# A change to a kernel

A Trainium2 kernel in Tile. Each change is traced through the code before it is run; then its result is given, and at the end why.

## The inputs

From the reference program:

~~~python
kernel_name = 'mk_gnn_ffn_d1_gnn_r8_1ae234'
~~~

The reference program's inputs, by name, type and shape:

~~~text
x: float32 [6250, 512]
src: int32 [100000]
dst: int32 [100000]
edge_attr_8: float32 [100000, 8]
L0_gnn_Wq: float32 [512, 512]
L0_gnn_bq: float32 [512]
L0_gnn_Wk: float32 [512, 512]
L0_gnn_bk: float32 [512]
L0_gnn_Wv: float32 [512, 512]
L0_gnn_bv: float32 [512]
L0_gnn_Wo: float32 [512, 512]
L0_gnn_bo: float32 [512]
L0_ffn_Wa: float32 [3, 160, 160]
L0_ffn_ba: float32 [3, 160]
L0_ffn_Ws: float32 [3, 160, 160]
L0_ffn_bs: float32 [3, 160]
~~~

## The kernel

This version passes the check below. Parts that the changes do not touch are left out, as marked.

~~~python
import math
from contextlib import ExitStack
import concourse.bass as bass
import concourse.tile as tile
from concourse import mybir
from concourse.ap import dram_disjoint_views
from concourse._compat import with_exitstack
F32 = mybir.dt.float32
I32 = mybir.dt.int32
BF16 = mybir.dt.bfloat16
AF = mybir.ActivationFunctionType
OP = mybir.AluOpType
AX = mybir.AxisListType
ET = mybir.EngineType
PSUM = bass.MemoryType.PSUM
DRAM = bass.MemoryType.DRAM
P = 128
NEG = -1e30
FLOOR = -1e29
EPS = 1e-5
LOB = 17
OFF = 2048
LOM = (1 << LOB) - 1
ROW = 9
GB = 4
TK = 512
LA = 2
CAP = [34] + [25, 24, 23, 22, 21, 21, 20, 20, 20, 19, 19, 19] + [18] * 5 + [17] * 4 + [16] * 5 \
    + [15] * 5 + [14] * 4 + [13] * 4 + [12] * 3 + [11] * 3 + [10, 9, 8]
PART = 12
CG = 16
# ... lines 32 to 35 left out
):
    nc = tc.nc
    N, D = x.shape
    E = src.shape[0]
    H = edge_attr.shape[1]
    DK = D // H
    KC = D // P
    GE = Wa.shape[1]
    assert D == 512 and H == 8 and GE == 160
    NB = -(-N // P)
    NP = NB * P
    CE = -(-E // P)
    REM = E - (P - 1) * CE
    LO = 1024
    NK = P * LO
    assert 0 < REM <= CE and CE + NB <= LO and NB <= 64 and P * CE < LOM and NP + OFF < (1 << 14)
    assert len(CAP) == NB and N > (NB - 1) * P
    SCALE = 1.0 / math.sqrt(DK)
    PARTS = ((0, 112), (112, P - 1))
    LASTR = N - (NB - 1) * P
    const = ctx.enter_context(tc.tile_pool(name="const", bufs=1))
    dram = ctx.enter_context(tc.tile_pool(name="dram", bufs=1, space=DRAM))
    def ctile(shape, name, dt=F32, pool=const):
        return pool.tile(shape, dt, tag=name, name=name)
# ... lines 60 to 66 left out
    nc.vector.tensor_copy(part, part_i)
    ident = ctile([P, P], "ident")
    nc.vector.tensor_scalar(ident, iota, part, None, op0=OP.is_equal)
    eps = ctile([P, 1], "eps")
    nc.vector.memset(eps, EPS)
# ... lines 72 to 81 left out
    def on_all(a, start, n):
        return bass.AP(tensor=a.tensor, offset=a.offset + start, ap=[[0, P], [1, n]])
    def gather(dst_t, table, idx):
        nc.gpsimd.indirect_dma_start(
            out=dst_t, out_offset=None, in_=table,
            in_offset=bass.IndirectOffsetOnAxis(ap=idx, axis=0))
    ow = ctx.enter_context(tc.tile_pool(name="ow", bufs=1))
# ... lines 89 to 102 left out
    def zeros(shape, name):
        t = ctile(shape, name, pool=ow)
        nc.gpsimd.memset(t, 0.0)
        return t
    w0 = zeros([8, (NC4 + 1) * P], "w0")
    w2 = zeros([P, NC4 + 1, 2 * NC4], "w2")
    b0 = ctile([P, NC4 + 1], "b0", pool=ow)
    b1 = ctile([P, NC4 + 1], "b1", pool=ow)
    b2 = ctile([P, NC4, 2], "b2", pool=ow)
    w1mm = [ctile([P, P], f"w1mm{s}", pool=ow) for s in range(2)]
# ... lines 113 to 119 left out
    def sort_rows(a, o, l):
        pat = "p (h w l) -> p h w l"
        av, ov = a.rearrange(pat, w=2, l=l), o.rearrange(pat, w=2, l=l)
        nc.vector.tensor_tensor(ov[:, :, 0, :], av[:, :, 0, :], av[:, :, 1, :], op=OP.min)
        nc.vector.tensor_tensor(ov[:, :, 1, :], av[:, :, 0, :], av[:, :, 1, :], op=OP.max)
    def flip_rows(a, o, m):
        av, ov = a.rearrange("p (h m) -> p h m", m=m), o.rearrange("p (h m) -> p h m", m=m)
        h = m // 2
        nc.vector.tensor_tensor(ov[:, :, :h], av[:, :, :h], av[:, :, m - 1:h - 1:-1], op=OP.min)
        nc.vector.tensor_tensor(ov[:, :, h:], av[:, :, h:], av[:, :, h - 1::-1], op=OP.max)
    def sort_all(bufs, nh, nl, sgn, alt, psum, tick):
# ... lines 131 to 135 left out
        def steps(v, todo):
            nonlocal cur
            for i, (f, l) in enumerate(todo):
                f(v[cur], v[1 - cur], l)
                cur = 1 - cur
                tick(len(todo) - 1 - i)
        def falling(n):
            return [(sort_rows, 1 << j) for j in range(n - 1, -1, -1)]
        nlb = nl.bit_length() - 1
        steps(lv, [st_ for k in range(1, nlb + 1)
                   for st_ in [(flip_rows, 1 << k)] + falling(k - 1)])
        for d in range(1, nh.bit_length()):
            for j0 in range(0, nj, 4):
                j1 = min(j0 + 4, nj)
                pt = psum.tile([P, 4 * P], F32, tag="st", name="st")
                for j in range(j0, j1):
                    nc.tensor.transpose(pt[:, (j - j0) * nh:(j - j0 + 1) * nh],
                                        lv[cur][:, j * P:(j + 1) * P], ident[:nh, :nh])
                nc.vector.tensor_tensor(
                    hv[1 - cur][:, j0 * nh:j1 * nh].rearrange("p (j h) -> p j h", h=nh),
# ... lines 156 to 159 left out
            for j0 in range(0, nj, 4):
                j1 = min(j0 + 4, nj)
                pt = psum.tile([P, 4 * P], F32, tag="st", name="st")
                for j in range(j0, j1):
                    nc.tensor.transpose(pt[:nh, (j - j0) * P:(j - j0 + 1) * P],
                                        hv[cur][:, j * nh:(j + 1) * nh], ident)
                nc.vector.tensor_copy(lv[1 - cur][:, j0 * P:j1 * P], pt[:nh, :(j1 - j0) * P])
            cur = 1 - cur
            steps(lv, falling(nlb))
        return lv[cur]
    with tc.tile_pool(name="sort", bufs=1, side="right") as sp, \
            tc.tile_pool(name="node", bufs=1, side="right") as wp, \
            tc.tile_pool(name="node2", bufs=2, side="right") as np2, \
            tc.tile_pool(name="sps", bufs=2, space=PSUM) as sps, \
            tc.tile_pool(name="nps", bufs=2, space=PSUM) as nps, \
# ... lines 175 to 190 left out
        nc.vector.tensor_scalar(twice, part, float(P - 1), float(CE - REM), op0=OP.is_equal,
                                op1=OP.mult)
        nc.vector.tensor_scalar(num_i, num_i, twice, None, op0=OP.subtract)
        nc.vector.tensor_scalar(col_i, col_i, twice, float(NP + OFF), op0=OP.is_lt, op1=OP.mult)
        nc.vector.tensor_scalar(ki[:, CE:], src_i[:, CE:], float(OFF), None, op0=OP.add)
# ... lines 196 to 213 left out
        SG = 7
        NG = -(-NB // SG)
# ... lines 216 to 220 left out
        def nrows(b):
            return min(P, N - b * P)
        def load_x(b):
            xts[b] = np2.tile([P, D], F32, tag="xt", name="xt", bufs=3 * SG)
            nc.sync.dma_start(xts[b][:nrows(b)], x[b * P:b * P + nrows(b)])
# ... lines 226 to 232 left out
        def load_row(row):
            t = np2.tile([65, D], F32, tag="row", name="row", bufs=2)
            nc.gpsimd.memset(t, 0.0)
            for i in S3:
                nc.sync.dma_start(t[i:i + 1], row.rearrange("(o n) -> o n", o=1))
            return t
        def split(o, t, n):
            m = S3[2] + n
            nc.vector.memset(o, 0.0)
            h = np2.tile([66, D], BF16, tag="half", name="half", bufs=2)
            nc.vector.tensor_copy(h[:m], t)
            nc.vector.tensor_copy(o[0:n], h[0:n])
            nc.vector.tensor_tensor(t, t, h[:m], op=OP.subtract)
            h = np2.tile([66, D], BF16, tag="half", name="half", bufs=2)
            nc.vector.tensor_copy(h[:m], t)
            nc.vector.tensor_copy(o[32:32 + n], h[32:32 + n])
            nc.vector.tensor_tensor(t, t, h[:m], op=OP.subtract)
            nc.vector.tensor_copy(o[64:64 + n], t[64:64 + n])
        split(bk3, load_row(bk), 1)
        for b in range(SG, 2 * SG):
            load_x(b)
        def stats(b):
            r = nrows(b)
            jk = np2.tile([P, D], F32, tag="jk", name="jk", bufs=1)
            nc.scalar.activation(jk[:r], xts[b][:r], AF.Copy, scale=-1.0 / D,
                                 accum_out=mean[:r, b:b + 1])
            jk = np2.tile([P, D], F32, tag="jk", name="jk", bufs=1)
            nc.scalar.activation(jk[:r], xts[b][:r], AF.Square, bias=mean[:r, b:b + 1], scale=1.0,
                                 accum_out=rstd[:r, b:b + 1])
        def group_sd(g):
            g0, g1 = g * SG, min(g * SG + SG, NB)
            nc.scalar.activation(rstd[:, g0:g1], rstd[:, g0:g1], AF.Sqrt, bias=eps, scale=1.0 / D)
        def group_rstd(g):
            g0, g1 = g * SG, min(g * SG + SG, NB)
            nc.vector.reciprocal(rstd[:, g0:g1], rstd[:, g0:g1])
            nc.vector.tensor_tensor(shft[:, g0:g1], mean[:, g0:g1], rstd[:, g0:g1], op=OP.mult)
        def norm(b):
            r = nrows(b)
            xn = np2.tile([P, D], F32, tag="xn", name="xn", bufs=4)
            xt = xts.pop(b)
            nc.sync.dma_start(xx_d[b * P:b * P + r, :D], xt[:r])
            nc.scalar.activation(xn[:r], xt[:r], AF.Identity, bias=shft[:r, b:b + 1],
                                 scale=rstd[:r, b:b + 1])
            nc.sync.dma_start(xx_d[b * P:b * P + r, D:], xn[:r])
            return xn
        def turn(b, xn):
            r = nrows(b)
            pt = nps.tile([P, KC, P], F32, tag="tr", name="tr")
            for c in range(KC):
                nc.tensor.transpose(pt[:, c, :r], xn[:r, c * P:(c + 1) * P], ident[:r, :r])
            xnT = np2.tile([P, KC, P], F32, tag="xnT", name="xnT", bufs=3)
            nc.scalar.copy(xnT[:, :, :r], pt[:, :, :r])
            return xnT
        def node_work():
# ... lines 287 to 294 left out
            for b in range(NB):
# ... lines 296 to 299 left out
                kvt = np2.tile([P, 2 * D], F32, tag="kvt", name="kvt", bufs=6)
                for i, nm_ in enumerate("kv"):
                    pm = nps.tile([P, D], F32, tag="mm", name="pm", bufs=4)
# ... lines 303 to 307 left out
                    if i == 0:
                        nc.tensor.matmul(pm[:r], ones3[:, :r], bk3, start=False, stop=True)
                        yield
                    nc.scalar.copy(kvt[:r, i * D:(i + 1) * D], pm[:r])
                nc.sync.dma_start(kv_d[b * P:b * P + r], kvt[:r])
                del xnT[b]
                if b + 3 < NB:
                    xn[b + 3] = norm(b + 3)
                for _ in range(3 if seen < b + 2 * SG else 1):
                    if seen < NB:
                        stats(seen)
# ... lines 319 to 324 left out
                if b == 3:
                    group_rstd(1)
                elif (b + 6) % SG == 0 and 2 <= (b + 6) // SG < NG:
                    group_rstd((b + 6) // SG)
                yield
        CB = 196
        eg_cm = tc.tile_pool(name="edge", bufs=2, side="right")
# ... lines 332 to 335 left out
        def load_edges(c0):
            c1 = min(c0 + CB, CE)
            bt = eg.tile([P, CB, H], F32, tag="bt", name="bt")
            dt_ = eg.tile([P, CB], I32, tag="dt", name="dt")
# ... lines 340 to 346 left out
            if last:
# ... lines 348 to 350 left out
                nc.sync.dma_start(dt_[P - 1:, :last], dst[r0:r0 + last].rearrange(
                    "(p c) -> p c", p=1))
            return bt, dt_, c0, c1
        def load_step(s, w):
            wn = eg.tile([P, 2, GE], F32, tag="wn", name="wn")
            nc.sync.dma_start(wn[:, 0, :], w[1, :P, :])
            nc.sync.dma_start(wn[:R2, 1, :], w[1, P:, :])
            return wn
        rows = []
        def other_work():
# ... lines 361 to 365 left out
            yield
            chunks = list(range(0, CE, CB))
            cur = load_edges(chunks[0])
            for i in range(6):
                yield
            for i in range(len(chunks)):
                nxt = load_edges(chunks[i + 1]) if i + 1 < len(chunks) else None
                for _ in range(5):
                    yield
                bt, dt_, c0, c1 = cur
                R = eg.tile([P, CB, ROW], F32, tag="R", name="R")
# ... lines 377 to 393 left out
            for i in S3:
                nc.gpsimd.tensor_copy(bv3[:, :, i], bvc)
                nc.gpsimd.memset(one3[:, i + 1:i + 2], 1.0)
            wns = [load_step(s, w) for s, w in enumerate((Wa, Ws))]
            for s, (w, b_) in enumerate(((Wa, ba), (Ws, bs))):
                for p_ in range(2):
                    c = 2 * s + p_
                    cl = slice(c * R2, (c + 1) * R2)
                    with nc.allow_non_contiguous_dma(reason="a few columns of small matrices"):
# ... lines 403 to 410 left out
                        nc.sync.dma_start(w2[cl, NC4, 2 * c:2 * c + 2], wc[P:])
                        for l, bt in ((0, b0), (1, b1)):
                            bc = b_[l].rearrange("(p n) -> p n", n=1)
                            nc.sync.dma_start(bt[:, c:c + 1], bc[:P])
                            nc.sync.dma_start(bt[cl, NC4:], bc[P:])
                        nc.sync.dma_start(b2[:, c, :], on_all(b_, 2 * GE + 100, 2))
                    yield
            for _ in range(6):
                yield
            pb = nps.tile([P, D], F32, tag="tr", name="pb")
            for c in range(KC):
                nc.tensor.matmul(pb[:66], bv3[:, c, :], wo[:, c, :], start=(c == 0), stop=False)
            nc.tensor.matmul(pb[:66], one3, bor, start=False, stop=True)
            bot = ctile([66, D], "bot", pool=wp)
            nc.scalar.copy(bot, pb[:66])
            rows.extend([(bq3, bqt, 1), (bo3, bot, 2)])
            yield
            for s, wn in enumerate(wns):
                pt = [nps.tile([P, D], F32, tag="tr", name="ptw") for _ in range(2)]
                for ic, (i0, ni) in enumerate(((0, P), (P, R2))):
                    nc.tensor.transpose(pt[ic][:ni, :P], wn[:, 0, i0:i0 + ni], ident)
                    nc.tensor.transpose(pt[ic][:ni, P:GE], wn[:R2, 1, i0:i0 + ni], ident[:R2, :R2])
                nc.scalar.copy(w1mm[s], pt[0][:, :P])
                for p_ in range(2):
# ... lines 435 to 445 left out
        def work(units):
            count[1] += units
            while count[1] >= 1:
                count[1] -= 1
                next(nodes, None)
        def tick(left):
            count[0] += 1
            if count[0] > 12 and left > 1:
                work(2.2 if left < 11 else 1.7)
            if count[0] % 3 == 0:
                next(others, None)
# ... lines 457 to 461 left out
        gp = ctx2.enter_context(tc.tile_pool(name="gr", bufs=7, side="right"))
# ... lines 463 to 466 left out
        dg = ctile([P, P], "dg", pool=sp)
        nc.vector.tensor_scalar(dg, ident, F0, None, op0=OP.mult)
        ones = ctile([P, P], "ones", pool=sp)
        nc.gpsimd.memset(ones, 1.0)
        pF = sps.tile([P, 4 * P], F32, tag="st", name="pF")
        nc.tensor.matmul(pF[:, :P], ones, dg, start=True, stop=True)
        Fr = ctile([P, P], "Fr", pool=sp)
        nc.vector.tensor_copy(Fr, pF[:, :P])
# ... lines 475 to 481 left out
        for c0 in range(0, NB, SG):
            n = min(SG, NB - c0)
            cmp = gp.tile([P, SG, P], F32, tag="gr", name="cmp")
# ... lines 485 to 492 left out
        for b in range(NB):
            gr = gp.tile([P, LO], F32, tag="gr", name="gr")
# ... lines 495 to 501 left out
        pP = sps.tile([P, 4 * P], F32, tag="st", name="pP")
        nc.tensor.transpose(pP[:64, :P], Pn, ident)
        nc.tensor.transpose(pP[:NB, P:P + 1], Pn[0:1, 1:NB + 1], ident[0:1, 0:1])
        PT = ctile([64, P + 1], "PT", pool=sp)
        nc.vector.tensor_copy(PT[:, :P], pP[:64, :P])
        nc.vector.tensor_copy(PT[:NB, P:], pP[:NB, P:P + 1])
        dgT = ctile([64, P], "dgT", pool=sp)
        nc.vector.tensor_tensor(dgT[:NB], PT[:NB, 1:], PT[:NB, :P], op=OP.subtract)
        nc.vector.tensor_scalar(dgT[:NB], dgT[:NB], -1.0, None, op0=OP.add)
        dgT_i = ctile([64, P], "dgT_i", I32, pool=sp)
# ... lines 512 to 519 left out
        pT = sps.tile([P, 4 * P], F32, tag="st", name="pT")
        nc.tensor.transpose(pT[:, :64], srt2, ident[:64, :64])
        pk_i = ctile([P, 64], "pk_i", I32, pool=sp)
        nc.vector.tensor_copy(pk_i, pT[:, :64])
# ... lines 524 to 541 left out
    with nc.allow_non_contiguous_dma(reason="columns of a small table"):
        over = nc.values_load(over_i[0:1, 0:1], min_val=0, max_val=1,
                              skip_runtime_bounds_check_because="it is the result of a comparison")
    main = dict(reuse_waits="tile")
    ap_ = ctx.enter_context(tc.tile_pool(name="ap", bufs=2, **main))
    kvp = ctx.enter_context(tc.tile_pool(name="kvp", bufs=11, **main))
    o2 = ctx.enter_context(tc.tile_pool(name="o2", bufs=1, **main))
    ops = ctx.enter_context(tc.tile_pool(name="ops", bufs=2, space=PSUM, **main))
    def decode(kg, first, C, f0, t, nbuf, ids=None):
        kgi = kg.bitcast(I32)
        fl = ap_.tile([P, first + C], I32, tag="fl" + t, name="fl", bufs=min(nbuf, 2))
        nc.vector.tensor_scalar(fl, kgi, LOB, None, op0=OP.logical_shift_right)
        if ids is not None:
            nc.vector.tensor_copy(f0, fl[:, 0:1])
            nc.vector.tensor_scalar(ids, fl[:, 0:1], float(-OFF), None, op0=OP.add)
        neg = ap_.tile([P, C], F32, tag="neg" + t, name="neg", bufs=nbuf)
        nc.vector.tensor_scalar(neg, fl[:, first:], f0, NEG, op0=OP.not_equal, op1=OP.mult)
        eid = ap_.tile([P, C], I32, tag="eid" + t, name="eid", bufs=nbuf)
        nc.vector.tensor_scalar(eid, kgi[:, first:], LOM, None, op0=OP.bitwise_and)
        return neg, eid
    turn_ = [0, 0]
    assert CG * H <= P
    pp = ops.tile([P, 4 * P], F32, tag="pp", name="pp", bufs=1)
    def softmax(lg, rec, neg, m0, den0):
        n = lg.shape[1]
        nc.vector.scalar_tensor_tensor(lg, lg, SCALE, rec[:, :, 1:], op0=OP.mult, op1=OP.add)
        nc.vector.tensor_tensor(lg, lg, neg[:, :, None].to_broadcast([P, n, H]), op=OP.add)
        m = ap_.tile([P, H], F32, tag="m", name="m", bufs=3)
        nc.vector.tensor_reduce(m, lg.rearrange("p c h -> p h c"), AX.X, OP.max)
        if m0 is None:
            nc.vector.tensor_scalar(m, m, FLOOR, None, op0=OP.max)
        else:
            nc.vector.tensor_tensor(m, m, m0, op=OP.max)
        nc.vector.tensor_tensor(lg, lg, m[:, None, :].to_broadcast([P, n, H]), op=OP.subtract)
        nc.scalar.activation(lg, lg, AF.Exp)
        turn_[1] ^= 1
        p_ps = pp[:, (2 + turn_[1]) * P:(2 + turn_[1]) * P + n * H].rearrange(
            "p (c h) -> p c h", h=H)
        nc.scalar.copy(p_ps, lg)
        den = ap_.tile([P, H], F32, tag="den", name="den", bufs=3)
        nc.vector.tensor_reduce(den, lg.rearrange("p c h -> p h c"), AX.X, OP.add)
        cor = None
        if m0 is not None:
            cor = ap_.tile([P, H], F32, tag="cor", name="cor")
            nc.vector.tensor_tensor(cor, m0, m, op=OP.subtract)
            nc.scalar.activation(cor, cor, AF.Exp)
            nc.vector.tensor_tensor(den0, den0, cor, op=OP.mult)
            nc.vector.tensor_tensor(den, den, den0, op=OP.add)
        return m, den, cor, p_ps
    def heads(t):
        return t.rearrange("p (h d) -> p h d", h=H)
    def add_to(y, p_y, cor):
        nc.vector.tensor_tensor(y, y, cor[:, :, None].to_broadcast([P, H, DK]), op=OP.mult)
        nc.vector.tensor_tensor(y, y, heads(p_y), op=OP.add)
    def divide(y, sums, den):
        turn_[0] ^= 1
        some = some3[turn_[0]]
        nc.vector.tensor_scalar(some[:, 0:65:32], den[:, 0:1].to_broadcast([P, 3]), 0.5, None,
                                op0=OP.is_gt)
        nc.vector.tensor_scalar(den, den, 0.5, None, op0=OP.max)
        nc.vector.reciprocal(den, den)
        nc.vector.tensor_tensor(
            y, sums, den[:, :, None].to_broadcast([P, H, DK]), op=OP.mult)
        return some, pp[:66, turn_[0] * P:(1 + turn_[0]) * P]
    def scatter(dst_t, src_t, idx, rows):
        nc.gpsimd.indirect_dma_start(
            out=dst_t, out_offset=bass.IndirectOffsetOnAxis(ap=idx[:rows], axis=0),
            in_=src_t[:rows], in_offset=None)
    def project(xg, s_):
        pt = ops.tile([P, KC, P], F32, tag="tr", name="tr", bufs=1)
        for c in range(KC):
            nc.tensor.transpose(pt[:, c, :], xg[:, D + c * P:D + (c + 1) * P], ident)
        xT = o2.tile([P, KC, P], F32, tag="xT", name="xT", bufs=2)
        nc.scalar.copy(xT, pt)
        yield
        q = s_["q"] = ops.tile([P, D], F32, tag="q", name="q")
        for c in range(KC):
            nc.tensor.matmul(q, xT[:, c, :], wq[:, c, :], start=(c == 0), stop=False)
        nc.tensor.matmul(q, ones3, bq3, start=False, stop=True)
    def dots(kvt, n, q, dot, s):
        k = kvt[:, :n, :D]
        nc.vector.tensor_tensor(k, k, q[:, None, :].to_broadcast([P, n, D]), op=OP.mult)
        nc.vector.tensor_reduce(
            dot[:, s:s + n, :], k.rearrange("p s (h d) -> p s h d", h=H), AX.X, OP.add)
    def weigh(kvt, n, p, p_ps, s, on_act):
        v = kvt[:, :n, D:].rearrange("p s (h d) -> p s h d", h=H)
        if on_act:
            for i in range(n):
                for h in range(H):
                    nc.scalar.mul(v[:, i, h], v[:, i, h], p[:, s + i, h:h + 1])
        else:
            nc.vector.tensor_tensor(
                v, v, p_ps[:, s:s + n, :, None].to_broadcast([P, n, H, DK]), op=OP.mult)
    def attend_out(y, some, xg, x1, mv):
        pt = ops.tile([P, KC, P], F32, tag="tr", name="tr", bufs=1)
        yf = y.rearrange("p h d -> p (h d)")
        for c in range(KC):
            nc.tensor.transpose(pt[:, c, :], yf[:, c * P:(c + 1) * P], ident)
        nc.tensor.transpose(some[1], some[0], ident)
        yT = o2.tile([P, KC, P], F32, tag="xT", name="yT", bufs=2)
        nc.scalar.copy(yT, pt)
        sT = o2.tile([66, P], BF16, tag="sT", name="sT", bufs=2)
        nc.scalar.copy(sT, some[1])
        yield
        pm = ops.tile([P, D], F32, tag="mm", name="pm2")
        for c in range(KC):
            nc.tensor.matmul(pm, yT[:, c, :], wo[:, c, :], start=(c == 0), stop=False)
        nc.tensor.matmul(pm, sT, bo3, start=False, stop=True)
        yield
        yield
        nc.vector.tensor_tensor(x1, pm, xg[:, :D], op=OP.add)
        st = o2.tile([P, 6], F32, tag="st", name="st", bufs=2)
        nc.vector.bn_stats(st, x1)
        nc.vector.bn_aggr(mv, st)
    def alu(x1, mv, n):
        sd = o2.tile([P, GB], F32, tag="sd", name="sd", bufs=2)
        nc.scalar.activation(sd[:, :n], mv[:, :n, 1], AF.Sqrt, bias=eps, scale=1.0)
        yield
        nc.vector.reciprocal(sd[:, :n], sd[:, :n])
        nb_ = o2.tile([P, GB], F32, tag="nb", name="nb", bufs=2)
        nc.vector.scalar_tensor_tensor(nb_[:, :n], mv[:, :n, 0], -1.0, sd[:, :n],
                                       op0=OP.mult, op1=OP.mult)
        s1 = o2.tile([P, GB], F32, tag="s1", name="s1", bufs=2)
        nc.vector.tensor_scalar(s1[:, :n], sd[:, :n], 1.0, None, op0=OP.add)
        xn = o2.tile([P, GB, P], F32, tag="xn", name="xn")
        for j in range(n):
            nc.vector.tensor_scalar(
                xn[:, j], x1[:, j, :P], mv[:, j, 0:1], sd[:, j:j + 1], op0=OP.subtract, op1=OP.mult)
            nc.scalar.activation(x1[:, j], x1[:, j], AF.Identity, bias=nb_[:, j:j + 1],
                                 scale=s1[:, j:j + 1])
        ntok = n * P
        yield
        sc = o2.tile([P, GB, 4 * 16], F32, tag="sc", name="sc")
# ... lines 675 to 677 left out
        nm = o2.tile([P, GB, 4], F32, tag="nm", name="nm")
        nc.vector.tensor_reduce(
            nm[:, :n], sc[:, :n].rearrange("p j (q k) -> p j q k", q=4), AX.X, OP.max)
        nz = o2.tile([P, GB, 4], F32, tag="nz", name="nz")
        nc.vector.tensor_scalar(nz[:, :n], nm[:, :n], 0.0, None, op0=OP.is_gt)
        nc.vector.tensor_scalar(nm[:, :n], nm[:, :n], -1.0, 16.0, op0=OP.mult, op1=OP.add)
        ft = o2.tile([P, GB, 2, 4], F32, tag="ft", name="ft")
# ... lines 685 to 690 left out
        pf = ops.tile([P, D], F32, tag="tr", name="pf", bufs=1)
        for j in range(n):
            nc.tensor.transpose(
                pf[:8, j * P:(j + 1) * P], ft[:, j].rearrange("p a f -> p (a f)"), ident)
        yield
        fT = o2.tile([8, GB * P], F32, tag="fT", name="fT")
        nc.vector.tensor_copy(fT[:, :ntok], pf[:8, :ntok])
        yf = o2.tile([8, GB * P], F32, tag="yf", name="yf")
        yield
        for t0 in range(0, ntok, TK):
            t1 = min(t0 + TK, ntok)
            nt = t1 - t0
            h1 = o2.tile([P, NC4 + 1, TK], F32, tag="h1", name="h1")
            for c in range(NC4 + 1):
                pm = ops.tile([P, D], F32, tag="mm", name="pm3")
                nc.tensor.matmul(pm[:, :nt], w0[:, c * P:(c + 1) * P], fT[:, t0:t1],
                                 start=True, stop=True)
                nc.scalar.activation(h1[:, c, :nt], pm[:, :nt], AF.Relu,
                                     bias=b0[:, c:c + 1], scale=1.0)
                if c % 2:
                    yield
            yield
            h2 = o2.tile([P, NC4 + 1, TK], F32, tag="h2", name="h2")
            for c in range(NC4 + 1):
                if c < NC4:
                    terms = [(w1mm[c // 2], c), (w1lm[c], NC4)]
                else:
                    terms = [(w1ml[k], k) for k in range(NC4)] + [(w1ll, NC4)]
                pm = ops.tile([P, D], F32, tag="mm", name="pm4")
                for i, (w, k) in enumerate(terms):
                    nc.tensor.matmul(pm[:, :nt], w, h1[:, k, :nt],
                                     start=(i == 0), stop=(i == len(terms) - 1))
                nc.scalar.activation(h2[:, c, :nt], pm[:, :nt], AF.Relu,
                                     bias=b1[:, c:c + 1], scale=1.0)
                if c % 2:
                    yield
            yield
            p3 = ops.tile([P, D], F32, tag="mm", name="p3")[:8]
            for c in range(NC4 + 1):
                nc.tensor.matmul(p3[:, :nt], w2[:, c, :], h2[:, c, :nt],
                                 start=(c == 0), stop=(c == NC4))
            yield
            nc.vector.tensor_copy(yf[:, t0:t1], p3[:, :nt])
        py = ops.tile([P, D], F32, tag="mm", name="py")[:, :GB * 8].rearrange(
            "p (j s k) -> p j s k", s=2, k=4)
        for j in range(n):
            nc.tensor.transpose(py[:, j].rearrange("p s k -> p (s k)"),
                                yf[:, j * P:(j + 1) * P], ident[:8, :8])
        yield
        fl = o2.tile([P, GB, 3], F32, tag="fl2", name="fl")
        nc.vector.tensor_scalar(fl[:, :n], xn[:, :n, 0:3], 0.5, None, op0=OP.is_gt)
        md = o2.tile([P, GB, 2], F32, tag="md", name="md")
        nc.vector.tensor_tensor(
            md[:, :n], fl[:, :n, 1:3], fl[:, :n, 0:1].to_broadcast([P, n, 2]), op=OP.mult)
        na = o2.tile([P, GB], F32, tag="na", name="na")
        nc.vector.tensor_scalar(na[:, :n], fl[:, :n, 1], -1.0, 1.0, op0=OP.mult, op1=OP.add)
        nc.vector.tensor_tensor(md[:, :n, 1], md[:, :n, 1], na[:, :n], op=OP.mult)
        ac = o2.tile([P, GB], F32, tag="ac", name="ac")
        nc.vector.tensor_tensor(ac[:, :n], md[:, :n, 0], md[:, :n, 1], op=OP.add)
        ys = o2.tile([P, GB, 2, 4], F32, tag="ys", name="ys")
# ... lines 751 to 756 left out
        yr = o2.tile([P, GB, 2, 2], F32, tag="yr", name="yr")
        nc.vector.tensor_tensor(
            yr[:, :n].rearrange("p j a k -> p j (a k)"), ys[:, :n, 0], ys[:, :n, 1], op=OP.add)
        de = o2.tile([P, GB, 33], F32, tag="de", name="de")
        nc.vector.scalar_tensor_tensor(
            de[:, :n, 32], yr[:, :n, 1, 1], 0.5, ac[:, :n], op0=OP.is_gt, op1=OP.mult)
        dg = o2.tile([P, GB, 2], F32, tag="dg", name="dg")
# ... lines 764 to 776 left out
    views = dram_disjoint_views(out, NB)
    st = {}
    def fetch_keys(b):
        C = CAP[b]
        t, nbuf = ("0", 1) if b == 0 else ("", LA + 3)
        kg = ap_.tile([P, C + 1], F32, tag="kg" + t, name="kg", bufs=min(nbuf, 3))
        gather(kg, words, pos_i[:, b:b + 1])
        st[b] = dict(kg=kg)
    def read_keys(b):
        C = CAP[b]
        t, nbuf = ("0", 1) if b == 0 else ("", LA + 3)
        f0 = ap_.tile([P, 1], F32, tag="f0", name="f0")
        neg, eid = decode(st[b]["kg"], 1, C, f0, t, nbuf, ids=nid[:, b:b + 1])
        rec = ap_.tile([P, C, ROW], F32, tag="rec" + t, name="rec", bufs=min(nbuf, LA + 2))
        st[b].update(neg=neg, rec=rec, eid=eid, left=list(range(C)))
    def fetch_rec(b, n):
        s_ = st[b]
        for s in s_["left"][:n]:
            gather(s_["rec"][:, s, :], rec_d, s_["eid"][:, s:s + 1])
        s_["left"] = s_["left"][n:]
    ends = {}
    def fetch_nodes(b):
        if b - 4 in ends:
            run(ends.pop(b - 4))
        xg = ap_.tile([P, 2 * D], F32, tag="xg", name="xg", bufs=4)
        gather(xg, xx_d, nid[:, b:b + 1])
        st[b]["xg"] = xg
    going = []
    alus = []
    groups = {}
    def pump(more=False):
        for g in list(going) + alus[:1] + (alus[:1] if more else []):
            if next(g, True):
                for l in (going, alus):
                    if g in l:
                        l.remove(g)
    def run(g):
        while alus and g in alus and g is not alus[0]:
            run(alus[0])
        for _ in g:
            pass
        for l in (going, alus):
            if g in l:
                l.remove(g)
    def group_end(g, n):
        x1, mv, _ = groups[g]
        for _ in alu(x1, mv, n):
            yield
        for _ in range(4):
            yield
        for j in range(n):
            yield
            scatter(views[g + j], x1[:, j], nid[:, g + j:g + j + 1],
                    LASTR if g + j == NB - 1 else P)
    first = (NB - 2) % GB or GB
    heads_of = [0] + list(range(first, NB - 2, GB)) + [NB - 2]
    head = {b: max(g for g in heads_of if g <= b) for b in range(NB)}
    def start_group(g):
        i = heads_of.index(g)
        if i > 1 and heads_of[i - 2] in groups:
            run(groups.pop(heads_of[i - 2])[2])
        groups[g] = [o2.tile([P, GB, D], F32, tag="x1", name="x1", bufs=2),
                     o2.tile([P, GB, 2], F32, tag="mv", name="mv", bufs=2), None]
    def part_end(b, i, parts, p_y, cor, den):
        yield
        s_ = st[b]
        if i:
            y = s_["y"]
            nc.vector.tensor_tensor(y, y, cor[:, :, None].to_broadcast([P, H, DK]), op=OP.mult)
        yield
        yield
        if i:
            nc.vector.tensor_tensor(y, y, heads(p_y), op=OP.add)
        else:
            y = s_["y"] = o2.tile([P, H, DK], F32, tag="y", name="y", bufs=2)
            if parts > 1:
                nc.scalar.copy(y, heads(p_y))
        if i < parts - 1:
            return
        some = divide(y, y if i else heads(p_y), den)
        yield
        g = head[b]
        if g == b:
            start_group(g)
        x1, mv, _ = groups[g]
        for _ in attend_out(y, some, s_["xg"], x1[:, b - g], mv[:, b - g]):
            yield
        del st[b]
        if b == NB - 1 or head[b + 1] != g:
            groups[g][2] = group_end(g, b - g + 1)
            alus.append(groups[g][2])
    with tc.manual_schedule(engines={ET.PE, ET.Activation, ET.DVE, ET.Pool}):
        for b in range(LA + 2):
            fetch_keys(b)
            read_keys(b)
            if 0 < b <= LA:
                fetch_rec(b - 1, P)
        fetch_nodes(0)
        run(project(st[0]["xg"], st[0]))
        for b in range(NB):
            C = CAP[b]
            s_ = st[b]
            rec, q = s_["rec"], s_["q"]
            ahead = b + LA if b + LA < NB else None
            parts = -(-C // PART)
            m = den = None
            for i in range(parts):
                s0, s1 = C * i // parts, C * (i + 1) // parts
                n_ = s1 - s0
                dot = ap_.tile([P, n_, H], F32, tag="dot", name="dot", bufs=2)
                kvs = []
                for s in range(s0, s1, 2):
                    n = min(2, s1 - s)
                    kvt = kvp.tile([P, 2, 2 * D], F32, tag="kv", name="kv")
                    for k in range(n):
                        gather(kvt[:, k, :], kv_d, rec[:, s + k, 0:1].bitcast(I32))
                    kvs.append((kvt, n, s - s0))
                    if ahead is not None:
                        fetch_rec(ahead, 2)
                    if s == s0 and i == 0:
                        if b + LA + 2 < NB:
                            fetch_keys(b + LA + 2)
                        if b + 1 < NB:
                            fetch_nodes(b + 1)
                    pump(b > NB - 12)
                    if s == s0 and i == parts - 1 and b + 1 < NB:
                        pj = project(st[b + 1]["xg"], st[b + 1])
                        going.append(pj)
                    dots(kvt, n, q, dot, s - s0)
                    if s == s0 + 2 and i == parts - 1 and b + LA + 2 < NB:
                        read_keys(b + LA + 2)
                if i == parts - 1 and ahead is not None:
                    fetch_rec(ahead, P)
                m, den, cor, p_ps = softmax(dot, rec[:, s0:s1], s_["neg"][:, s0:s1], m, den)
                p_y = ops.tile([P, D], F32, tag="p_y", name="p_y")
                for k, (kvt, n, s) in enumerate(kvs):
                    weigh(kvt, n, dot, p_ps, s, k % 4 == 1)
                    for j in range(n):
                        nc.tensor.matmul(p_y, ident, kvt[:, j, D:], start=(s + j == 0),
                                         stop=(s + j == n_ - 1))
                ends[b] = part_end(b, i, parts, p_y, cor, den)
                going.append(ends[b])
            if b + 1 < NB:
                run(pj)
        while going or alus:
            pump()
    def general(b, rows):
        pc = o2.tile([P, 1], I32, tag="g_pc", name="pc")
        with nc.allow_non_contiguous_dma(reason="a column of a small table"):
            nc.sync.dma_start(pc, pos_d.rearrange("(b p) -> p b", p=P)[:, b])
        k0 = o2.tile([P, 1], F32, tag="g_k0", name="k0")
        gather(k0, words, pc)
        f_i = o2.tile([P, 1], I32, tag="g_f", name="f_i")
        nc.vector.tensor_scalar(f_i, k0.bitcast(I32), LOB, None, op0=OP.logical_shift_right)
        f0 = o2.tile([P, 1], F32, tag="g_f0", name="f0")
        nc.vector.tensor_copy(f0, f_i)
        ids = o2.tile([P, 1], I32, tag="g_id", name="ids")
        nc.vector.tensor_scalar(ids, f_i, float(-OFF), None, op0=OP.add)
        dg_i = o2.tile([P, 1], I32, tag="g_dg", name="dg_i")
        gather(dg_i, deg_d.rearrange("(m n) -> m n", n=1), ids)
        dg_f = o2.tile([P, 1], F32, tag="g_df", name="dg_f")
        nc.vector.tensor_copy(dg_f, dg_i)
        pt = ops.tile([P, D], F32, tag="tr", name="ptg", bufs=1)
        nc.tensor.transpose(pt[0:1, :P], dg_f, ident)
        nr = o2.tile([1, 1], F32, tag="g_nr", name="nr")
        nc.vector.tensor_reduce(nr, pt[0:1, :P], AX.X, OP.max)
        nr_i = o2.tile([1, 1], I32, tag="g_ni", name="nr_i")
        nc.vector.tensor_scalar(nr_i, nr, 1.0, float(CG - 1), op0=OP.max, op1=OP.add)
        nc.vector.tensor_scalar(nr_i, nr_i, CG.bit_length() - 1, None, op0=OP.logical_shift_right)
        xg = ap_.tile([P, 2 * D], F32, tag="xg", name="xgg", bufs=4)
        gather(xg, xx_d, ids)
        s_ = {}
        run(project(xg, s_))
        q = s_["q"]
        y = o2.tile([P, H, DK], F32, tag="y", name="y", bufs=2)
        nc.vector.memset(y, 0.0)
        m = o2.tile([P, H], F32, tag="g_m", name="m")
        nc.vector.memset(m, FLOOR)
        den = o2.tile([P, H], F32, tag="g_d", name="den")
        nc.vector.memset(den, 0.0)
        rounds = nc.values_load(
            nr_i[0:1, 0:1], min_val=1, max_val=-(-E // CG),
            skip_runtime_bounds_check_because="no node has more edges than there are")
        with tc.For_i(0, rounds, 1):
            nc.vector.tensor_scalar(pc, pc, 1.0, float(NK - CG), op0=OP.add, op1=OP.min)
            kg = ap_.tile([P, CG], F32, tag="kg", name="kgg", bufs=3)
            gather(kg, words, pc)
            nc.vector.tensor_scalar(pc, pc, float(CG - 1), None, op0=OP.add)
            neg, eid = decode(kg, 0, CG, f0, "", LA + 3)
            rec = ap_.tile([P, CG, ROW], F32, tag="rec", name="recg", bufs=LA + 2)
            for s in range(CG):
                gather(rec[:, s, :], rec_d, eid[:, s:s + 1])
            dot = ap_.tile([P, CG, H], F32, tag="dot", name="dotg", bufs=2)
            kvs = []
            for s in range(0, CG, 2):
                kvt = kvp.tile([P, 2, 2 * D], F32, tag="kv", name="kvg")
                for i in range(2):
                    gather(kvt[:, i, :], kv_d, rec[:, s + i, 0:1].bitcast(I32))
                kvs.append((kvt, 2, s))
                dots(kvt, 2, q, dot, s)
            mx, dx, cor, p_ps = softmax(dot, rec, neg, m, den)
            nc.vector.tensor_copy(m, mx)
            nc.vector.tensor_copy(den, dx)
            p_y = ops.tile([P, D], F32, tag="p_y", name="p_yg")
            for kvt, n, s in kvs:
                weigh(kvt, n, dot, p_ps, s, False)
                for j in range(n):
                    nc.tensor.matmul(p_y, ident, kvt[:, j, D:], start=(s + j == 0),
                                     stop=(s + j == CG - 1))
            add_to(y, p_y, cor)
        some = divide(y, y, den)
        mv = o2.tile([P, GB, 2], F32, tag="mv", name="mv", bufs=2)
        x1 = o2.tile([P, GB, D], F32, tag="x1", name="x1", bufs=2)
# ... lines 990 to 996 left out
_INS = ['x', 'src', 'dst', 'edge_attr_8', 'L0_gnn_Wq', 'L0_gnn_bq', 'L0_gnn_Wk', 'L0_gnn_bk', 'L0_gnn_Wv',
        'L0_gnn_bv', 'L0_gnn_Wo', 'L0_gnn_bo', 'L0_ffn_Wa', 'L0_ffn_ba', 'L0_ffn_Ws', 'L0_ffn_bs']
def kernel(**inputs):
    import numpy as _np
    import concourse.bacc as _bacc
    import concourse.tile as _tile
    from concourse import mybir as _mybir
    from concourse.bass_utils import run_bass_kernel_spmd as _run
    nc = _bacc.Bacc("TRN2", target_bir_lowering=False, num_devices=1)
    arrays, args = {}, []
    for name in _INS:
        a = _np.ascontiguousarray(inputs[name])
        arrays[f"in_{name}_dram"] = a
        args.append(nc.dram_tensor(f"in_{name}_dram", a.shape, _mybir.dt.from_np(a.dtype), kind="ExternalInput").ap())
    shape = inputs["x"].shape
    args.append(nc.dram_tensor("out_0_dram", shape, _mybir.dt.float32, kind="ExternalOutput").ap())
    with _tile.TileContext(nc) as tc:
        gnn_ffn_kernel(tc, *args)
    r = _run(nc, [arrays], core_ids=[0])
    return r.results[0]["out_0_dram"]
~~~

## The check

Each version is built for the chip and then run in the instruction-level simulator with its race detector on. The run must end, and the outputs must be finite and agree with the reference within bounds. A version can fail by a data race, a semaphore race, a deadlock, NaN or inf, wrong values, a read of memory that it has not written, or a refusal by the build. The simulator fills memory that was never written with NaN and refuses most reads of bytes that still belong to an earlier tile. Tile gives a tile its slot at its first write; tiles of one tag take their slots in the order in which the code first writes them, while other ready work may be reordered; a deadlock over slots is found when the kernel is built.

## Change 1, to the kernel above

~~~diff
--- before.py
+++ after.py
@@ -1,5 +1,6 @@
 import math
 from contextlib import ExitStack
+from functools import partial
 import concourse.bass as bass
 import concourse.tile as tile
 from concourse import mybir
@@ -562,11 +563,11 @@
     turn_ = [0, 0]
     assert CG * H <= P
     pp = ops.tile([P, 4 * P], F32, tag="pp", name="pp", bufs=1)
-    def softmax(lg, rec, neg, m0, den0):
+    def softmax(lg, rec, neg, m0):
         n = lg.shape[1]
         nc.vector.scalar_tensor_tensor(lg, lg, SCALE, rec[:, :, 1:], op0=OP.mult, op1=OP.add)
         nc.vector.tensor_tensor(lg, lg, neg[:, :, None].to_broadcast([P, n, H]), op=OP.add)
-        m = ap_.tile([P, H], F32, tag="m", name="m", bufs=3)
+        m = ap_.tile([P, H], F32, tag="m", name="m", bufs=4)
         nc.vector.tensor_reduce(m, lg.rearrange("p c h -> p h c"), AX.X, OP.max)
         if m0 is None:
             nc.vector.tensor_scalar(m, m, FLOOR, None, op0=OP.max)
@@ -578,16 +579,19 @@
         p_ps = pp[:, (2 + turn_[1]) * P:(2 + turn_[1]) * P + n * H].rearrange(
             "p (c h) -> p c h", h=H)
         nc.scalar.copy(p_ps, lg)
+        cor = None
+        if m0 is not None:
+            cor = ap_.tile([P, H], F32, tag="cor", name="cor", bufs=3)
+            nc.vector.tensor_tensor(cor, m0, m, op=OP.subtract)
+            nc.scalar.activation(cor, cor, AF.Exp)
+        return m, cor, p_ps
+    def total(lg, cor, den0):
         den = ap_.tile([P, H], F32, tag="den", name="den", bufs=3)
         nc.vector.tensor_reduce(den, lg.rearrange("p c h -> p h c"), AX.X, OP.add)
-        cor = None
-        if m0 is not None:
-            cor = ap_.tile([P, H], F32, tag="cor", name="cor")
-            nc.vector.tensor_tensor(cor, m0, m, op=OP.subtract)
-            nc.scalar.activation(cor, cor, AF.Exp)
+        if cor is not None:
             nc.vector.tensor_tensor(den0, den0, cor, op=OP.mult)
             nc.vector.tensor_tensor(den, den, den0, op=OP.add)
-        return m, den, cor, p_ps
+        return den
     def heads(t):
         return t.rearrange("p (h d) -> p h d", h=H)
     def add_to(y, p_y, cor):
@@ -649,6 +653,7 @@
         nc.tensor.matmul(pm, sT, bo3, start=False, stop=True)
         yield
         yield
+        yield
         nc.vector.tensor_tensor(x1, pm, xg[:, :D], op=OP.add)
         st = o2.tile([P, 6], F32, tag="st", name="st", bufs=2)
         nc.vector.bn_stats(st, x1)
@@ -707,9 +712,7 @@
                                  start=True, stop=True)
                 nc.scalar.activation(h1[:, c, :nt], pm[:, :nt], AF.Relu,
                                      bias=b0[:, c:c + 1], scale=1.0)
-                if c % 2:
-                    yield
-            yield
+                yield
             h2 = o2.tile([P, NC4 + 1, TK], F32, tag="h2", name="h2")
             for c in range(NC4 + 1):
                 if c < NC4:
@@ -722,13 +725,12 @@
                                      start=(i == 0), stop=(i == len(terms) - 1))
                 nc.scalar.activation(h2[:, c, :nt], pm[:, :nt], AF.Relu,
                                      bias=b1[:, c:c + 1], scale=1.0)
-                if c % 2:
-                    yield
-            yield
+                yield
             p3 = ops.tile([P, D], F32, tag="mm", name="p3")[:8]
             for c in range(NC4 + 1):
                 nc.tensor.matmul(p3[:, :nt], w2[:, c, :], h2[:, c, :nt],
                                  start=(c == 0), stop=(c == NC4))
+            yield
             yield
             nc.vector.tensor_copy(yf[:, t0:t1], p3[:, :nt])
         py = ops.tile([P, D], F32, tag="mm", name="py")[:, :GB * 8].rearrange(
@@ -736,6 +738,7 @@
         for j in range(n):
             nc.tensor.transpose(py[:, j].rearrange("p s k -> p (s k)"),
                                 yf[:, j * P:(j + 1) * P], ident[:8, :8])
+        yield
         yield
         fl = o2.tile([P, GB, 3], F32, tag="fl2", name="fl")
         nc.vector.tensor_scalar(fl[:, :n], xn[:, :n, 0:3], 0.5, None, op0=OP.is_gt)
@@ -804,8 +807,8 @@
     going = []
     alus = []
     groups = {}
-    def pump(more=False):
-        for g in list(going) + alus[:1] + (alus[:1] if more else []):
+    def pump():
+        for g in list(going) + alus[:1]:
             if next(g, True):
                 for l in (going, alus):
                     if g in l:
@@ -865,6 +868,20 @@
         if b == NB - 1 or head[b + 1] != g:
             groups[g][2] = group_end(g, b - g + 1)
             alus.append(groups[g][2])
+    waiting = []
+    def sums(b, i, parts, dot, cor, p_ps, kvs, n_):
+        s_ = st[b]
+        den = s_["den"] = total(dot, cor, s_.get("den"))
+        p_y = ops.tile([P, D], F32, tag="p_y", name="p_y")
+        for k, (kvt, n, s) in enumerate(kvs):
+            weigh(kvt, n, dot, p_ps, s, k % 4 == 1)
+            for j in range(n):
+                nc.tensor.matmul(p_y, ident, kvt[:, j, D:], start=(s + j == 0),
+                                 stop=(s + j == n_ - 1))
+            if b > NB - 16 and k % 2:
+                pump()
+        ends[b] = part_end(b, i, parts, p_y, cor, den)
+        going.append(ends[b])
     with tc.manual_schedule(engines={ET.PE, ET.Activation, ET.DVE, ET.Pool}):
         for b in range(LA + 2):
             fetch_keys(b)
@@ -879,7 +896,7 @@
             rec, q = s_["rec"], s_["q"]
             ahead = b + LA if b + LA < NB else None
             parts = -(-C // PART)
-            m = den = None
+            m = None
             for i in range(parts):
                 s0, s1 = C * i // parts, C * (i + 1) // parts
                 n_ = s1 - s0
@@ -898,26 +915,25 @@
                             fetch_keys(b + LA + 2)
                         if b + 1 < NB:
                             fetch_nodes(b + 1)
-                    pump(b > NB - 12)
+                    pump()
                     if s == s0 and i == parts - 1 and b + 1 < NB:
                         pj = project(st[b + 1]["xg"], st[b + 1])
                         going.append(pj)
                     dots(kvt, n, q, dot, s - s0)
+                    if s == s0:
+                        for f in waiting:
+                            f()
+                        waiting.clear()
                     if s == s0 + 2 and i == parts - 1 and b + LA + 2 < NB:
                         read_keys(b + LA + 2)
                 if i == parts - 1 and ahead is not None:
                     fetch_rec(ahead, P)
-                m, den, cor, p_ps = softmax(dot, rec[:, s0:s1], s_["neg"][:, s0:s1], m, den)
-                p_y = ops.tile([P, D], F32, tag="p_y", name="p_y")
-                for k, (kvt, n, s) in enumerate(kvs):
-                    weigh(kvt, n, dot, p_ps, s, k % 4 == 1)
-                    for j in range(n):
-                        nc.tensor.matmul(p_y, ident, kvt[:, j, D:], start=(s + j == 0),
-                                         stop=(s + j == n_ - 1))
-                ends[b] = part_end(b, i, parts, p_y, cor, den)
-                going.append(ends[b])
+                m, cor, p_ps = softmax(dot, rec[:, s0:s1], s_["neg"][:, s0:s1], m)
+                waiting.append(partial(sums, b, i, parts, dot, cor, p_ps, kvs, n_))
             if b + 1 < NB:
                 run(pj)
+        for f in waiting:
+            f()
         while going or alus:
             pump()
     def general(b, rows):
@@ -974,7 +990,8 @@
                     gather(kvt[:, i, :], kv_d, rec[:, s + i, 0:1].bitcast(I32))
                 kvs.append((kvt, 2, s))
                 dots(kvt, 2, q, dot, s)
-            mx, dx, cor, p_ps = softmax(dot, rec, neg, m, den)
+            mx, cor, p_ps = softmax(dot, rec, neg, m)
+            dx = total(dot, cor, den)
             nc.vector.tensor_copy(m, mx)
             nc.vector.tensor_copy(den, dx)
             p_y = ops.tile([P, D], F32, tag="p_y", name="p_yg")
~~~

### Trace

1. Diff inventory.
- Import of `partial`.
- `softmax` loses `den0`; tag "m" goes from 3 to 4 slots, "cor" from 2 (the pool default) to 3. `cor` moves ahead of the denominator.
- New `total` holds the `den` reduction (tag "den", 3 slots).
- `attend_out`: one more `yield` between the `pm` matmuls (PSUM tag "mm", 2 slots) and the add into `x1`.
- `alu`: a yield per column block, and one more after `p3` and after `py` (both "mm").
- `pump` loses `more`, so one `alus` step per pump.
- New `waiting` and `sums`: `total`, `weigh`, the `p_y` matmuls and `part_end` are deferred to the next part; for `b > NB - 16` a pump runs after every odd `k`.
- Main loop: `waiting` is drained after the first `dots` of a part, and once after the loop.
- `general`: calls `softmax`, then `total`.

2. Names and captured values. `partial(sums, b, i, parts, dot, cor, p_ps, kvs, n_)` binds values when it is made, so rebinding `dot` and `kvs` in the next part does no harm. `sums` as a parameter of `divide` only shadows locally. `s_ = st[b]` still exists: `del st[b]` is in `part_end`, created at the end of `sums`. `s_.get("den")` is None at i=0, where `cor` is None too; at i=1 it is the value stored by i=0. Each part drains the one before, in order.

3. Are kv slots enough? A part has at most 12 edges, six `kvt` tiles, of 11 slots. At the drain, six old and one new are live, 7. The twelfth tile from the start of part i is the sixth of part i+1, gathered after `sums(i)` was issued. `sums` needs nothing later on Pool. The first `dots` of part i+1 stands before the drain on DVE, but its gather is already written. No cycle.

4. `dot`, 2 slots. Part i+1 writes its `dot` while `dot(i)` waits. The slot is that of i-1, whose `sums` was issued inside part i. Then `sums(i)` reads `dot(i)` before `dot(i+2)` exists. Its contents after `Exp` are not touched until `weigh`. Holds.

5. `p_ps` halves. `turn_[1]` alternates the columns from 2P and 3P of `pp`. `softmax(i)` fills one half; `sums(i)` reads it before `softmax(i+1)` is even issued, since the drain is at `s == s0`. Pumps in between write only `pp[:66, ...]`, the first two quarters. They share a bank, with accesses by PE, ACT and DVE, but it is one tile, which gets dependencies per bank. A width of 12*8=96 columns fits 128.

6. `p_y`, 2 slots. `part_end` reads it on its fourth `next`. The distance from `sums(i)` to `sums(i+1)` is the kvt count of part i+1: at least 3 (C=13 splits 6 and 7, so 3 then 4). Two distances give at least 7 pumps, above four. At the tail, `sums(46)` runs in b=47 at s0; three pumps follow, then `sums(47)` writes `p_y(47)`, whose slot was `p_y(45)`, read long before.

7. Is `y` there when `part_end(i+1)` takes `s_["y"]`? Part 0 makes it on next 4; part 1 reads it on its next 2. For C=13, part 1 has 4 kvts, so its generator starts four pumps later and reads on pump 6 of the first. For C=14 likewise in b=32 and 33. The rescaling by `cor` therefore follows the first write.

8. Lifetimes of `cor`, `m`, `den`. `cor(i)` is last read on next 2 of `part_end(i)`, at least two pumps after the drain; `cor(i+3)` comes far later. `m(i)` is needed only until `softmax(i+1)`. `den(last)` is changed by `divide` on next 4, and three slots cover at least nine pumps. The sums are unchanged: `den0*cor + den`.

9. Tag "mm", now held longer. Counting `part_end`: next 4 divide, 5 transposes, 6 `pm` matmul, 9 add. So `pm` spans 6 to 9. Can two blocks' `pm` overlap? Blocks to b=32 have at least two parts, eight kvts. Blocks from b=36 on are shorter but get extra pumps: b=46 (9 edges) has five, plus those in `sums(45)`. The worst is 46 to 47: three pumps in the loop and two inside `sums(47)` (k=1, 3), a distance of 5, so the second `pm` comes at 11. One `pm` plus one of `alu`'s (`pm3`, `pm4`, `p3` or `py`, one at a time: `p3` is copied out before `py` is written) is two. It fits, provided slots are taken from a free pool.

10. Tag "tr", one slot. `pf` in `alu` stays live over a yield; a transpose by `project` or `attend_out` in the next pump is issued before the `fT` copy. DVE reaches `fT` in the same pump without needing that transpose, since `xT` and `yT` go through ACT and their results are used later. The danger is a `run` that completes `attend_out` up to the DVE add while `pf` is open. `fetch_nodes(b+1)` runs `ends.pop(b-3)`. For b=46: block 43's generator starts at s0 of 44; five pumps remain there, three occur inside `sums(44)`, and five in 45 counting its first ones, of which that of 46 is not yet made: about 13. Ten nexts exhaust it. Earlier blocks have more, e.g. 7+8 for b near 32. `run(pj)` is followed by a pump before the dependent `dots`, which issues `fT`. No cycle is reached.

11. `start_group(g)` runs group i-2 to its end inside `part_end`. With slower pumping that group may be unfinished, which only makes `run` do more. It is set by then: for g=46 it is group 38, closed by block 41. A neighbour's `pm` is gone, since the previous block's generator is past next 9 at this block's next 5 (distance at least five, five and four being covered as 46's distance is larger). `x1` with two slots stays safe because the old group's scatters are issued first.

12. Pumps inside `sums` step generators in `going`; the caller is the main code, not a generator, so no re-entry. `p_y` accumulation is open meanwhile; other matmuls go to other tiles, hence other banks, and `start=(s + j == 0)` clears only its own bank, as the Trainium skill's PSUM page states for the zero region. `project(b+1)` may be stepped early; `q` has two slots and `q(b-1)` has no readers left.

13. `general`: `total(dot, cor, den)` scales `den` in place, then `den` is overwritten by `dx`, as earlier. Its tail and part of `alu` (readers of `py`) are left out; not judged. Added SBUF is two [P, 8] F32 slots, 64 bytes; the whole total cannot be formed.

14. Weighing. The riskiest new access is the deferred read of `p_ps` and `dot` in `sums`; it is closed by the drain at `if s == s0:` ahead of the next `softmax`. The longer hold of "mm" remains the main residual risk, a slot deadlock, but the pump counts keep it within two. The forecast is a pass.

Verdict before the run: it passes the check (chance of passing: 80 in 100).

### Result

The version passed the check.

## Why change 1 passed

A near version deadlocked:

~~~text
DeadlockException: Deadlock detected!
Tile pm2_6397 (needed by I-6398, InstMatmult from kernel.py::652) is waiting for a slot of tag 'mm' of pool 'ops' (bufs=2); all of that tag's slots are held by pm3_6345, pm3_6347.
Tile kv_6726 (needed by I-6729, InstDMACopy from kernel.py::86) is waiting for a slot of tag 'kv' (without tag= or offset=, a tile's tag is its name) of pool 'kvp' (bufs=11); all of that tag's slots are held by kv_6319, kv_6384, kv_6428, kv_6453, kv_6469, kv_6506, kv_6572, kv_6595, kv_6612, kv_6633, kv_6662.
If the tiles on a line above must be live at the same time, raise bufs= for their tag or give some of them another tag.
[cut]
~~~

From that version to this one (the hunks that bear on the fault; one other is left out):

~~~diff
--- before.py
+++ after.py
@@ -707,22 +707,11 @@
             nt = t1 - t0
             h1 = o2.tile([P, NC4 + 1, TK], F32, tag="h1", name="h1")
-            made = []
-            def relu(h, b_):
-                for c, pm in made:
-                    nc.scalar.activation(h[:, c, :nt], pm[:, :nt], AF.Relu,
-                                         bias=b_[:, c:c + 1], scale=1.0)
-                made.clear()
             for c in range(NC4 + 1):
-                if c % 2 == 0:
-                    relu(h1, b0)
                 pm = ops.tile([P, D], F32, tag="mm", name="pm3")
                 nc.tensor.matmul(pm[:, :nt], w0[:, c * P:(c + 1) * P], fT[:, t0:t1],
                                  start=True, stop=True)
-                made.append((c, pm))
-                if c % 2:
-                    yield
-            yield
-            relu(h1, b0)
-            yield
+                nc.scalar.activation(h1[:, c, :nt], pm[:, :nt], AF.Relu,
+                                     bias=b0[:, c:c + 1], scale=1.0)
+                yield
             h2 = o2.tile([P, NC4 + 1, TK], F32, tag="h2", name="h2")
             for c in range(NC4 + 1):
@@ -731,16 +720,11 @@
                 else:
                     terms = [(w1ml[k], k) for k in range(NC4)] + [(w1ll, NC4)]
-                if c % 2 == 0:
-                    relu(h2, b1)
                 pm = ops.tile([P, D], F32, tag="mm", name="pm4")
                 for i, (w, k) in enumerate(terms):
                     nc.tensor.matmul(pm[:, :nt], w, h1[:, k, :nt],
                                      start=(i == 0), stop=(i == len(terms) - 1))
-                made.append((c, pm))
-                if c % 2:
-                    yield
-            yield
-            relu(h2, b1)
-            yield
+                nc.scalar.activation(h2[:, c, :nt], pm[:, :nt], AF.Relu,
+                                     bias=b1[:, c:c + 1], scale=1.0)
+                yield
             p3 = ops.tile([P, D], F32, tag="mm", name="p3")[:8]
             for c in range(NC4 + 1):
~~~

The place most easily broken is tag "mm" of `ops`, two slots shared by `attend_out`'s `pm` and by `alu`'s `pm3`, `pm4`, `p3` and `py`. In this version each column writes its tile and reads it with `nc.scalar.activation(h1[:, c, :nt], pm[:, :nt], AF.Relu,` before `yield`; `h2` does the same. So no `pm3` or `pm4` still needs its reader when another generator is stepped. Of `alu`'s tiles only `p3` or `py`, one at a time, spans a yield, and `pm` takes the other slot.

The near version put columns in `made`, yielded after the odd one, and called `relu` on resumption. Both slots then stayed with `pm3_6345` and `pm3_6347`, as the message says, while `pm2_6397` waited. `pump` steps `going` ahead of `alus`, so `pm2`'s matmul is written before that relu. The likely cycle, which the message does not name: PE stands at `pm2`, a later generator's transposes stand behind it, and their `nc.scalar.copy` stands on ACT before the relu that would free the slots. The `kv` line, with all 11 slots held, is likely a consequence.

The rule, inferred from the code and the message: under `manual_schedule`, a slot's release must not stand on its engine behind work that waits, directly or through another engine, for that slot.

On a chip. No chip run of this version is shown, and a pass in the simulator leaves that open.

The trace in hindsight. The forecast was right. Step 9 decided it: one `alu` tile at a time plus one `pm`. The result settles its slot-deadlock doubt.

False words:
- Step 6, "three pumps follow": five come before `sums(47)`. Also "is the kvt count of part i+1": from b=34 on, `sums` adds a pump for each odd `k`, so the count is only a floor there.
- Step 7, "on pump 6 of the first": pump 8 for C=13, since `sums` pumps twice first.
- Step 9, "b=46 (9 edges)": 10. "The worst is 46 to 47": that distance is 7; the 5 belongs to 47 to 48.
- Step 10, "Ten nexts exhaust it": nine. "five in 45": six, so 14, not "about 13". "Earlier blocks have more": b=42 to 45 have the same 14.
- Step 11, "for g=46 it is group 38, closed by block 41": NB is 49, heads are 39, 43, 47; g=47 runs group 39, closed by block 42.

Step 9's release of `py` rested on left-out lines.

To carry over. When generators share a PSUM tag and a yield is moved, count the tiles whose last reader is written only after that yield, and, where a generator stepped in between needs one of those slots, check that the reader does not stand on its engine behind work that waits, directly or through another engine, for that slot.
